# A change to a kernel

A Trainium2 kernel in raw Bass. Each change is traced through the code before it is run; then its result is given, and at the end why.

## The kernel

This version passes the check below. Parts that the changes do not touch are left out, as marked.

~~~python
import math
from contextlib import ExitStack
import numpy as np
import concourse.bass as bass
from concourse import mybir
F32 = mybir.dt.float32
BF16 = mybir.dt.bfloat16
ALU = mybir.AluOpType
ACT = mybir.ActivationFunctionType
AX = mybir.AxisListType
P = 128
BATCH, SEQ, DIM = 8, 1024, 256
KC = DIM // P
TT = SEQ // P
CH = 512
NCH = SEQ // CH
NFFF, LEAVES, NODES, LEAF_W, DEPTH = 3, 16, 15, 64, 4
HID = LEAVES * LEAF_W
HT = HID // P
BIG = 2.0 ** 100
HEADS, HD = 16, 16
PARTS = 4
SETS = BATCH * HEADS // 2
# ... lines 24 to 26 left out
KS = TERMS * HD
KM = KS + 3 * PARTS
RING = 4
STEPS = NCH * TT
SCALE = HD ** -0.5
LN_EPS = 1e-5
# ... lines 33 to 35 left out
    def __init__(self, base):
        self.base, self.at = base, 0
    def take(self, *shape, dt=F32):
        n = int(np.prod(shape))
        words = (n * (2 if dt == BF16 else 4) + 3) // 4
        words = (words + 7) // 8 * 8
        view = self.base[:, self.at:self.at + words]
        self.at += words
        if dt == BF16:
            view = view.bitcast(BF16)
        view = view[:, 0:n]
        if len(shape) > 1:
            names = "abcde"[:len(shape)]
            sizes = {k: v for k, v in zip(names, shape)}
            view = view.rearrange(f"p ({' '.join(names)}) -> p {' '.join(names)}", **sizes)
        return view
class Chain:
    def __init__(self, eng, sem, start=0):
        self.eng, self.sem, self.n = eng, sem, start
    def __call__(self, ins):
        ins.then_inc(self.sem, 1)
        self.n = self.n + 1
        self.eng.wait_ge(self.sem, self.n)
def rstd_newton(nc, link, out, var, guess, tmp):
    link(nc.vector.reciprocal(out, guess))
    link(nc.vector.tensor_tensor(tmp, out, out, ALU.mult))
    link(nc.vector.tensor_tensor(tmp, tmp, var, ALU.mult))
    link(nc.vector.tensor_scalar(tmp, tmp, -0.5, 1.5, ALU.mult, ALU.add))
    link(nc.vector.tensor_tensor(out, out, tmp, ALU.mult))
def ffn_stage(nc, ctx, base, ps, x, w, scratch):
    ar = Arena(base)
# ... lines 67 to 69 left out
    w1 = ar.take(NFFF, KC, HID)
    w2 = ar.take(NFFF, HT, DIM)
# ... lines 72 to 77 left out
    ident = ar.take(P)
# ... lines 79 to 81 left out
    qk = ar.take(2, KC, SEQ)
    v = ar.take(TT, DIM)
    prob = ar.take(2, SEQ)
    probT = ar.take(2, TT, P)
    ffn_out = ar.take(TT, DIM)
# ... lines 87 to 93 stand in the diff
    var_ready, guess_ready, xn_ready = sem("var_ready"), sem("guess_ready"), sem("xn_ready")
# ... lines 95 to 100 stand in the diff
    LINKS = 5 + 1 + 3 * TT
    assert A_PER % 4 == 0 and V_PER % 4 == 0
    units = [(f, c) for f in range(NFFF) for c in range(NCH)]
# ... lines 104 to 112 left out
    v_att = v_first + len(units) * (HT // 2 + 2)
    def bank_a(k):
        return ps[:, (k % 4) * CH:(k % 4) * CH + CH]
# ... lines 116 to 123 stand in the diff
            nc.sync.dma_start(xs, x[0].rearrange("(t p) d -> p t d", p=P)).then_inc(x_in, 16)
            for dst, name in ((nodeT, "nodeT"), (nodeb[0:NFFF * NODES], "nodeb"), (off_leaf, "off_leaf"),
# ... lines 126 to 133 stand in the diff
                sp.wait_ge(ring_a_used, b * A_PER + 2 + 4)
                sp.wait_ge(ring_v_used, b * V_PER + 2 + 4)
                nc.sync.dma_start(scratch["xnT"][b], xnT).then_inc(xnT_out, 16)
                sp.wait_ge(ffn_stored, b * 16)
                nc.sync.dma_start(ffn_out, x[b].rearrange("(t p) d -> p t d", p=P)).then_inc(sum_in, 16)
                sp.wait_ge(ring_v_used, b * V_PER + V_PER + 4)
                nc.sync.dma_start(scratch["ffn"][b].rearrange("(t p) d -> p t d", p=P), ffn_out).then_inc(ffn_stored, 16)
            sp.wait_ge(x_in, 16 * (BATCH + 1))
            sp.wait_ge(xnT_out, 16 * BATCH)
# ... lines 143 to 149 stand in the diff
                    return bank_a(k)
                def take_v(k):
                    pe.wait_ge(ring_v_used, b * V_PER + k + 1)
                    return bank_v(k)
# ... lines 154 to 163 left out
                for c in range(NCH):
                    bank = take_v(v_bits + c)
                    for k in range(KC):
                        last = nc.tensor.matmul(bank[0:NFFF * NODES, :], nodeT[:, k, :],
                                                xnT[:, k, c * CH:(c + 1) * CH], start=k == 0, stop=k == KC - 1)
                    last.then_inc(ring_v_full, 1)
                for c in range(NCH):
                    pe.wait_ge(ring_v_used, b * V_PER + v_bits + c + 1 + 4)
                    nc.tensor.matmul(take_a(a_sel + c), off_count, bits[:, c * CH:(c + 1) * CH],
# ... lines 173 to 178 stand in the diff
                        bank = (take_v if odd else take_a)(k)
                        cols = slice(c * CH, (c + 1) * CH)
                        nc.tensor.matmul(bank, off_leaf[:, f, t, :], bits[:, cols], start=True, stop=False)
                        for kc in range(KC):
                            last = nc.tensor.matmul(bank, w1[:, f, kc, t * P:(t + 1) * P], xnT[:, kc, cols],
                                                    start=False, stop=kc == KC - 1)
                        last.then_inc(ring_v_full if odd else ring_a_full, 1)
# ... lines 186 to 220 left out
                def turn(t):
                    pe.wait_ge(ring_a_used, b * A_PER + a_att + 2 * t + 2 + 4)
                    for h in range(2):
                        bank = take_v(v_prob(t) + h)
                        for q in range(4):
                            kt = 4 * h + q
                            last = nc.tensor.transpose(bank[:, q * P:(q + 1) * P],
                                                       prob[:, t % 2, kt * P:(kt + 1) * P], ident)
# ... lines 229 to 235 stand in the diff
                    last.then_inc(ring_v_full, 1)
                scores(0)
                for t in range(TT):
# ... lines 239 to 250 stand in the diff
                    return bank_a(k)
                act.wait_ge(xnT_out, b * 16)
                for k in range(KC):
                    nc.scalar.activation(xnT[:, k, CH:SEQ], full(k), ACT.Copy).then_inc(ring_a_used, 1)
                for c in range(NCH):
                    nc.scalar.activation(sel[:, c * CH:(c + 1) * CH], full(a_sel + c), ACT.Relu,
                                         scale=-1.0, bias=1.0).then_inc(ring_a_used, 1)
                for u, (f, c) in enumerate(units):
                    for t in range(0, HT, 2):
                        nc.scalar.activation(hid[:, u % 2, t, :], full(a_hid + u * (HT // 2) + t // 2), ACT.Relu,
                                             bias=b1[:, f * HT + t:f * HT + t + 1]).then_inc(ring_a_used, 1)
                act.wait_ge(var_ready, b + 2)
                nc.scalar.activation(guess, var, ACT.Sqrt).then_inc(guess_ready, 1)
                for t in range(TT):
# ... lines 265 to 274 stand in the diff
            def norm_stats(link, bb):
                dve.wait_ge(x_in, bb * 16 + 16)
                for t in range(TT):
                    ins = nc.vector.bn_stats(stats[:, t, :], xs[:, t, :])
                link(ins)
                nc.vector.memset(tmp, 0.0)
                for t in range(TT):
                    ins = nc.vector.bn_aggr(mv[:, t, :], stats[:, t, :])
                link(ins)
                nc.vector.tensor_scalar(var, mv[:, :, 1], LN_EPS, None, ALU.add).then_inc(var_ready, 1)
            def norm_apply(link, bb):
                dve.wait_ge(guess_ready, bb + 1)
                rstd_newton(nc, link, rstd, var, guess, tmp)
                for t in range(TT):
                    ins = nc.vector.tensor_scalar(xn[:, t, :], xs[:, t, :], mv[:, t, 0:1], rstd[:, t:t + 1],
                                                  ALU.subtract, ALU.mult)
                ins.then_inc(xn_ready, 1)
            link0(nc.vector.memset(bits, 1.0))
            nc.vector.memset(rowsum, 0.0).then_inc(ring_a_used, 4)
            nc.vector.memset(rowmax, 0.0).then_inc(ring_v_used, 4)
# ... lines 295 to 301 stand in the diff
                def full(k):
                    dve.wait_ge(ring_v_full, b * V_PER + k + 1)
                    return bank_v(k)
                dve.wait_ge(xnT_out, b * 16)
                for k in range(KC):
                    nc.vector.tensor_copy(xnT[:, k, 0:CH], full(k)).then_inc(ring_v_used, 1)
# ... lines 308 to 333 left out
                def row_max(t):
                    dve.wait_ge(ring_a_full, b * A_PER + a_att + 2 * t + 2)
                    bk = (a_att + 2 * t) % 4 * CH
# ... lines 337 to 342 stand in the diff
                    if t + 1 < TT:
                        row_max(t + 1)
# ... lines 345 to 356 stand in the diff
    rest = ar.take(2, SEQ)
    xnT = ar.take(KC, SEQ)
    wqk = ar.take(KC, 2, P)
# ... lines 360 to 363 left out
    ident = ar.take(P)
# ... lines 365 to 367 left out
    oset = ar.take(TT, P)
# ... lines 369 to 373 left out
    zeros = ar.take(SEQ, dt=BF16)
    lam_in = ar.take(4, HD)
# ... lines 376 to 383 stand in the diff
    slot_in = [sem(f"slot{s}_in") for s in range(RING)]
    oset_stored = sem("oset_stored")
    lam_dots, lam_exps = sem("lam_dots"), sem("lam_exps")
    aux_full, aux_used = sem("aux_full"), sem("aux_used")
    score_full, exp_done = sem("score_full"), sem("exp_done")
    value_done, value_copied, oturned = sem("value_done"), sem("value_copied"), sem("oturned")
    split_ready, oset_ready = sem("split_ready"), sem("oset_ready")
    mparts_ready, shift_ready = sem("mparts_ready"), sem("shift_ready")
    zeros_ready = sem("zeros_ready")
    dchain, pchain = sem("dchain"), sem("pchain")
    score = ps[:, 0:4 * CH].rearrange("p (a b) -> p a b", a=PARTS)
    value_bank = ps[:, 4 * CH:5 * CH]
    AUX = 3
    aux_bank = [ps[:, (5 + n) * CH:(6 + n) * CH] for n in range(AUX)]
# ... lines 398 to 404 stand in the diff
            out += [("v", n) for n in range(len(V_TILES))]
        if step in (1, 2, 3, 4) and s % 2 == 1 and not tail:
            out.append(("qk", step - 1))
        if step == 2 and not (tail and s == 3):
            out.append(("shift", 0))
        if step == 4 and s > 0:
# ... lines 411 to 416 stand in the diff
            out.append(("o", 2))
        return out
    def uses_before(s, step, kind, number, tail=False):
        count = 0
        for s2 in range(RING):
            for step2 in range(STEPS):
                for one in extras(s2, step2, tail):
                    count += 1
                    if (s2, step2, one) == (s, step, (kind, number)):
                        return count
        return count
    MAXIMA = PARTS * TT * NCH
    PROLOGUE = [("qk", 0, n) for n in range(4)] + [("v", 0, n) for n in range(len(V_TILES))] + [("qk", 1, n) for n in range(4)] + \
        [("max", 0, n) for n in range(MAXIMA)] + [("shift", 0, 0)] + [("max", 1, n) for n in range(MAXIMA)]
    PRO = len(PROLOGUE)
    PER_ITER = uses_before(RING, 0, "", 0)
    LAST_V = len(V_TILES) - 1
    assert PER_ITER % AUX == 0
    with nc.Block() as block:
        @block.sync
        def _(sp):
            nc.sync.dma_start(ident, w["ident"]).then_inc(consts_in, 16)
# ... lines 439 to 444 stand in the diff
                nc.sync.dma_start(xnT, scratch["xnT"][t // 4]).then_inc(tile_in, 16)
                nc.sync.dma_start(wqk, w["wqk"][t % 4]).then_inc(tile_in, 16)
                nc.sync.dma_start(wv, w["wv"][t % 4]).then_inc(tile_in, 16)
            def store_split(t):
                sp.wait_ge(split_ready, t * 4 + 4)
# ... lines 450 to 453 left out
            def load_set(t, half, slot):
                for a, parts in enumerate((TERM_Q, TERM_K)):
                    for i, part in enumerate(parts):
                        src = scratch["split"][t, a, part, 64 * half:64 * half + 64, :]
                        nc.sync.dma_start(ring[HD * i:HD * (i + 1), slot, a],
                                          src.rearrange("(j d) t -> d j t", d=HD)).then_inc(slot_in[slot], 16)
# ... lines 460 to 462 left out
            load_set(0, 1, 1)
            sp.wait_ge(aux_used, PROLOGUE.index(("v", 0, LAST_V)) + 1 + AUX)
# ... lines 465 to 471 stand in the diff
                        if not (tail and s == 2):
                            load_set(i * 2 + (s // 2 + 1), 1, (s + 3) % RING)
                        if not tail:
                            sp.wait_ge(aux_used, i * PER_ITER + (PRO + AUX + uses_before(s, 1, "v", LAST_V)))
                            load_tile(i * 2 + (s // 2 + 2))
# ... lines 477 to 488 stand in the diff
                pe.wait_ge(aux_used, k + 1)
            def project_qk(t, number, bank):
                a, c = number // 2, number % 2
                pe.wait_ge(tile_in, t * 48 + 48)
                for kc in range(KC):
                    last = nc.tensor.matmul(aux_bank[bank], wqk[:, kc, a, :], xnT[:, kc, c * CH:(c + 1) * CH],
# ... lines 495 to 532 left out
            def values(i, s, step):
                c, kt = step // TT, step % TT
                pe.wait_ge(exp_done, i * SCORES + (2 * (STEPS * s + step) + 2 + 2))
                if kt == 0:
                    pe.wait_ge(value_copied, i * (2 * RING) + (2 * s + c + 2))
                for j in range(PARTS):
                    last = nc.tensor.matmul(value_bank[32 * j:32 * j + 32, :],
# ... lines 540 to 546 stand in the diff
                    project_qk(n, number, k % AUX)
                elif kind == "v":
                    project_v(number, k % AUX)
# ... lines 550 to 555 left out
            def body(i, tail):
                k = 0
                for s in range(RING):
                    for step in range(STEPS):
# ... lines 560 to 562 left out
                        for n, (kind, number) in enumerate(todo + [("", 0)]):
# ... lines 564 to 577 left out
                            if kind == "v":
                                project_v(number, bank)
                            elif kind == "qk":
# ... lines 581 to 586 stand in the diff
                                if number == 0:
                                    pe.wait_ge(slot_in[(s + 2) % RING], i * 192 + 192 * (1 + (s + 2) // RING))
                                row_scores(number, (s + 2) % RING, bank)
# ... lines 590 to 593 left out
        def _(act):
# ... lines 595 to 600 left out
            def body(i):
                for s in range(RING):
                    for step in range(STEPS):
                        g = STEPS * s + step
                        act.wait_ge(value_done, i * (STEPS * RING) + (g + 1))
                        for h in range(2):
                            act.wait_ge(score_full, i * SCORES + (2 * g + h + 1))
                            nc.scalar.activation(prob[:, step % 2, 2 * h:2 * h + 2, :], score[:, 2 * h:2 * h + 2, :],
                                                 ACT.Exp, scale=SCALE).then_inc(exp_done, 1)
                        if step == TT:
# ... lines 611 to 616 stand in the diff
        @block.gpsimd
        def _(pool):
            def split_rest(t, used):
                for number in range(4):
                    a, c = number // 2, number % 2
                    cols = slice(c * CH, (c + 1) * CH)
                    pool.wait_ge(aux_used, used(number))
                    nc.gpsimd.tensor_tensor(split[:, a, 1, cols], rest[:, a, cols], zeros[:, 0:CH], ALU.add
                                            ).then_inc(pchain, 1)
# ... lines 626 to 633 stand in the diff
                last.then_inc(shift_ready, 1)
            pool.wait_ge(zeros_ready, 1)
# ... lines 636 to 638 left out
            def body(i, tail):
                def used(s, step, kind, number):
                    return i * PER_ITER + (PRO + AUX + uses_before(s, step, kind, number, tail))
# ... lines 642 to 651 stand in the diff
        @block.vector
        def _(dve):
            link = Chain(dve, dchain)
            nc.vector.memset(lam[:, 0:1], 0.0).then_inc(aux_used, AUX)
            nc.vector.memset(sign[:, :, 0], 1.0).then_inc(exp_done, 2)
            nc.vector.memset(sign[:, :, 2], 1.0).then_inc(value_done, 2)
# ... lines 658 to 663 stand in the diff
            dve.wait_ge(lam_loaded, 64)
            for n in range(2):
                link(nc.vector.tensor_tensor(lam_prod, lam_in[:, 2 * n], lam_in[:, 2 * n + 1], ALU.mult))
                ins = nc.vector.tensor_reduce(lam_dot[:, n:n + 1], lam_prod, AX.X, ALU.add)
# ... lines 668 to 675 left out
            def full(k):
                dve.wait_ge(aux_full, k + 1)
# ... lines 678 to 701 left out
            def read_shift(n, bank):
                dve.wait_ge(shift_ready, n)
                nc.vector.tensor_copy(mrow[KS:KM, :], aux_bf16[bank][KS:KM, :]).then_inc(aux_used, 1)
            def read_o(link, i, s, c, k, bank):
                src = aux_bank[bank].rearrange("p (q j d) -> p q j d", q=4, j=PARTS)
                link(nc.vector.reciprocal(linv, src[:, :, :, HD]))
                link(nc.vector.tensor_tensor(linv, linv, sign, ALU.mult))
                nc.vector.tensor_tensor(omul, src[:, :, :, 0:HD], linv.unsqueeze(3).to_broadcast([P, 4, PARTS, HD]),
# ... lines 710 to 716 stand in the diff
            for k, (kind, n, number) in enumerate(PROLOGUE):
                full(k)
                if kind == "qk":
# ... lines 720 to 722 left out
                elif kind == "shift":
                    read_shift(n, k % AUX)
                else:
                    read_max(link, number, k % AUX)
                    if number == MAXIMA - 1:
                        split_max(link, k + 1 + AUX)
# ... lines 729 to 735 stand in the diff
                link = Chain(dve, dchain, i * per_iter + links_before)
                k = 0
                for s in range(RING):
                    for step in range(STEPS):
                        for kind, number in extras(s, step, tail):
                            at = i * PER_ITER + (PRO + k)
# ... lines 742 to 744 left out
                            if kind == "v":
                                read_v(number, (s // 2 + 1) % 2, bank)
                            elif kind == "qk":
# ... lines 748 to 754 stand in the diff
                                if number == MAXIMA - 1:
                                    split_max(link, at + 1 + AUX)
# ... lines 757 to 880 stand in the diff
        side = leaf >> depth & 1
        path.append((cur, side))
# ... lines 883 to 895 left out
def build(nc, args):
    with ExitStack() as ctx:
        scratch = {
# ... lines 899 to 911 stand in the diff
    att = {k[len("L0_attn_"):]: v for k, v in a.items() if k.startswith("L0_attn_")}
    ffn = [{k[len("L0_ffn_q_"):]: v for k, v in a.items() if k.startswith(f"L0_ffn_{f}_")} for f in "qkv"]
    def chunks(m):
        return m.reshape(-1, P, m.shape[1]).transpose(1, 0, 2)
# ... lines 916 to 923 left out
    return {
# ... lines 925 to 927 left out
        "wo": chunks(att["Wo"]),
        "lq1": att["lambda_q1"], "lk1": att["lambda_k1"], "lq2": att["lambda_q2"], "lk2": att["lambda_k2"],
        "gamma": att["gamma"], "beta": att["beta"],
# ... lines 931 to 937 stand in the diff
        "off_count": count.astype(bf16),
        "pick": pick.astype(bf16),
        "ident": np.eye(P, dtype=np.float32),
# ... lines 941 to 946 left out
    arrays, args = {}, {}
    for name, value in laid_out(inputs).items():
        value = np.ascontiguousarray(value)
        arrays[f"in_{name}"] = value
        args[name] = nc.dram_tensor(f"in_{name}", value.shape, mybir.dt.from_np(value.dtype),
                                    kind="ExternalInput").ap()
# ... lines 953 to 956 left out
~~~

## The check

Each version is built for the chip and then run in the instruction-level simulator with its race detector on. The run must end, and the outputs must be finite and agree with the reference within bounds. A version can fail by a data race, a semaphore race, a deadlock, NaN or inf, wrong values, a read of memory that it has not written, or a refusal by the build. The simulator fills memory that was never written with NaN and refuses most reads of bytes that still belong to an earlier tile. The race detector takes semaphore waits and drains, with what follows from them, as order. Queue order serves between TensorE's matmuls and transposes, except in the row-tile case below; on another engine it does not order a compute instruction's write after an earlier compute instruction's read, whatever the distance. It also counts as data races, when nothing orders them, two engines on one PSUM bank and 32-partition quadrant, reads included; two matmuls from different row tiles of one tiling mode into one bank and quadrant; and two Pool instructions in which different Q7 cores both read or both write the same 16 partitions, the cores being counted from each operand's start partition. A wait on an engine's compute instruction covers its earlier compute instructions. Most reads of SBUF or PSUM bytes last written under another tensor's name are refused, padding included.

## Change 1, to the kernel above

~~~diff
--- before.py
+++ after.py
@@ -87,7 +87,7 @@
     stats = ar.take(TT, 6)
     mv = ar.take(TT, 2)
     var, guess, rstd, tmp = ar.take(TT), ar.take(TT), ar.take(TT), ar.take(TT)
-    rowmax, nbias, rowsum, rinv = ar.take(2, 1), ar.take(2, 1), ar.take(2, 1), ar.take(2, 1)
+    rowmax, nbias, rowsum, rinv = ar.take(2, 1), ar.take(2, 1), ar.take(TT, 1), ar.take(2, 1)
     def sem(name):
         return ctx.enter_context(nc.semaphore("f_" + name))
     weights_in, x_in, xnT_out, ffn_stored = sem("weights_in"), sem("x_in"), sem("xnT_out"), sem("ffn_stored")
@@ -95,6 +95,7 @@
     ring_a_full, ring_a_used = sem("ring_a_full"), sem("ring_a_used")
     ring_v_full, ring_v_used = sem("ring_v_full"), sem("ring_v_used")
     sum_in = sem("sum_in")
+    w_in = [sem(f"w{f}_in") for f in range(NFFF)]
     nbias_ready, dchain = sem("nbias_ready"), sem("dchain")
     A_PER = 2 + 2 + NFFF * NCH * HT // 2 + 2 * TT
     V_PER = 2 + 2 + NFFF * NCH * (HT // 2 + 2) + 3 * TT
@@ -116,8 +117,10 @@
     def bank_v(k):
         return ps[:, (4 + k % 4) * CH:(4 + k % 4) * CH + CH]
     def v_prob(t):
-        return v_att + 3 * t
-    N_W = 10
+        return v_att + 2 * t + max(t - 1, 0)
+    def v_value(t):
+        return v_prob(t + 1) + 2 if t < TT - 1 else v_value(t - 1) + 1
+    N_SMALL = 7
     with nc.Block() as block:
         @block.sync
         def _(sp):
@@ -126,8 +129,8 @@
                               (off_count, "off_count"), (ident, "ident"), (b1, "b1"), (b2, "b2")):
                 nc.sync.dma_start(dst, w[name]).then_inc(weights_in, 16)
             for f in range(NFFF):
-                nc.sync.dma_start(w1[:, f], w["w1"][f]).then_inc(weights_in, 16)
-            nc.sync.dma_start(w2, w["w2"]).then_inc(weights_in, 16)
+                nc.sync.dma_start(w1[:, f], w["w1"][f]).then_inc(w_in[f], 16)
+                nc.sync.dma_start(w2[:, f], w["w2"][f]).then_inc(w_in[f], 16)
             with sp.Fori(0, BATCH) as b:
                 sp.wait_ge(xn_ready, b + 1)
                 nc.sync.dma_start(xs, x[(b + 1) % BATCH].rearrange("(t p) d -> p t d", p=P)).then_inc(x_in, 16)
@@ -143,7 +146,7 @@
             sp.wait_ge(ffn_stored, 16 * BATCH)
         @block.tensor
         def _(pe):
-            pe.wait_ge(weights_in, 16 * (N_W + 1))
+            pe.wait_ge(weights_in, 16 * N_SMALL)
             with pe.Fori(0, BATCH) as b:
                 def take_a(k):
                     pe.wait_ge(ring_a_used, b * A_PER + k + 1)
@@ -173,6 +176,7 @@
                                      start=True, stop=True).then_inc(ring_a_full, 1)
                 def hidden(u):
                     f, c = units[u]
+                    pe.wait_ge(w_in[f], 32)
                     for t in range(HT):
                         odd = t % 2
                         k = t // 2 + (v_hid(u) if odd else a_hid + u * (HT // 2))
@@ -229,7 +233,7 @@
                         last.then_inc(ring_v_full, 1)
                 def values(t):
                     pe.wait_ge(ring_v_used, b * V_PER + v_prob(t) + 2 + 4)
-                    bank = take_v(v_prob(t) + 2)
+                    bank = take_v(v_value(t))
                     for kt in range(TT):
                         last = nc.tensor.matmul(bank[:, 0:DIM], probT[:, t % 2, kt, :], v[:, kt, :],
                                                 start=kt == 0, stop=kt == TT - 1)
@@ -239,12 +243,14 @@
                     if t + 1 < TT:
                         scores(t + 1)
                     turn(t)
-                    values(t)
+                    if t > 0:
+                        values(t - 1)
+                values(TT - 1)
         @block.scalar
         def _(act):
             act.wait_ge(var_ready, 1)
             nc.scalar.activation(guess, var, ACT.Sqrt).then_inc(guess_ready, 1)
-            act.wait_ge(weights_in, 16 * (N_W + 1))
+            act.wait_ge(weights_in, 16 * N_SMALL)
             with act.Fori(0, BATCH) as b:
                 def full(k):
                     act.wait_ge(ring_a_full, b * A_PER + k + 1)
@@ -265,10 +271,10 @@
                     full(a_att + 2 * t + 1)
                     act.wait_ge(nbias_ready, b * TT + t + 1)
                     if t >= 2:
-                        act.wait_ge(ring_v_used, b * V_PER + v_prob(t - 2) + 3 + 4)
+                        act.wait_ge(ring_v_used, b * V_PER + v_prob(t - 2) + 2 + 4)
                     bk = (a_att + 2 * t) % 4 * CH
                     nc.scalar.activation(prob[:, t % 2, :], ps[:, bk:bk + SEQ], ACT.Exp, scale=FFN_SCALE,
-                                         bias=nbias[:, t % 2], accum_out=rowsum[:, t % 2]).then_inc(ring_a_used, 2)
+                                         bias=nbias[:, t % 2], accum_out=rowsum[:, t]).then_inc(ring_a_used, 2)
         @block.vector
         def _(dve):
             link0 = Chain(dve, dchain)
@@ -295,7 +301,7 @@
             norm_stats(link0, 0)
             norm_apply(link0, 0)
             n0 = link0.n
-            dve.wait_ge(weights_in, 16 * (N_W + 1))
+            dve.wait_ge(weights_in, 16 * N_SMALL)
             per_batch = 2 + 5 + TT * 2
             with dve.Fori(0, BATCH) as b:
                 link = Chain(dve, dchain, b * per_batch + n0)
@@ -337,6 +343,10 @@
                     link(nc.vector.tensor_reduce(rowmax[:, t % 2], ps[:, bk:bk + SEQ], AX.X, ALU.max))
                     nc.vector.tensor_scalar(nbias[:, t % 2], rowmax[:, t % 2], -FFN_SCALE, None, ALU.mult
                                             ).then_inc(nbias_ready, 1)
+                def value(t):
+                    link(nc.vector.reciprocal(rinv[:, t % 2], rowsum[:, t]))
+                    nc.vector.scalar_tensor_tensor(ffn_out[:, t, :], full(v_value(t))[:, 0:DIM], rinv[:, t % 2],
+                                                   ffn_out[:, t, :], ALU.mult, ALU.add).then_inc(ring_v_used, 1)
                 row_max(0)
                 dve.wait_ge(sum_in, b * 16 + 16)
                 for t in range(TT):
@@ -345,12 +355,12 @@
                     for h in range(2):
                         nc.vector.tensor_copy(probT[:, t % 2, 4 * h:4 * h + 4, :].rearrange("p a b -> p (a b)"),
                                               full(v_prob(t) + h)).then_inc(ring_v_used, 1)
-                    link(nc.vector.reciprocal(rinv[:, t % 2], rowsum[:, t % 2]))
-                    nc.vector.scalar_tensor_tensor(ffn_out[:, t, :], full(v_prob(t) + 2)[:, 0:DIM], rinv[:, t % 2],
-                                                   ffn_out[:, t, :], ALU.mult, ALU.add).then_inc(ring_v_used, 1)
+                    if t > 0:
+                        value(t - 1)
                     if t == 3:
                         norm_apply(link, b + 1)
-def attention_stage(nc, ctx, base, ps, w, scratch):
+                value(TT - 1)
+def attention_stage(nc, ctx, base, ps, w, scratch, out):
     ar = Arena(base)
     ring = ar.take(RING, 2, PARTS, SEQ, dt=BF16)
     split = ar.take(2, 3, SEQ, dt=BF16)
@@ -376,8 +386,11 @@
     lam_prod = ar.take(HD)
     lam_dot, lam_exp, lam = ar.take(2), ar.take(2), ar.take(1)
     sign = ar.take(4, PARTS)
+    proj = OutputGroup(nc, ctx, ar, "a_")
     def sem(name):
         return ctx.enter_context(nc.semaphore("a_" + name))
+    o_zeroed, o_zero_stored, group_in, group_out = (
+        sem("o_zeroed"), sem("o_zero_stored"), sem("group_in"), sem("group_out"))
     consts_in, lam_loaded = sem("consts_in"), sem("lam_loaded")
     tile_in = sem("tile_in")
     split_stored = sem("split_stored")
@@ -398,7 +411,7 @@
     aux_bf16 = [a.bitcast(BF16) for a in aux_bank]
     ITERS = SETS // RING
     SCORES = 2 * STEPS * RING
-    V_TILES = ((0, 3), (3, 6), (6, 8))
+    V_TILES = ((0, TT),)
     def extras(s, step, tail):
         out = []
         if step == 1 and s % 2 == 0 and not (tail and s == 2):
@@ -411,6 +424,8 @@
             out.append(("o", 1))
         if step == 11:
             out.append(("o", 0))
+        if s == 2 and step in (5, 6, 8, 9):
+            out.append(("turn" if step < 8 else "out", step % 5 if step < 8 else step - 8))
         if not (tail and s >= 2):
             out += [("max", 4 * step + n) for n in range(4)]
         if s == RING - 1 and step == STEPS - 1:
@@ -439,6 +454,7 @@
             nc.sync.dma_start(identb, w["identb"]).then_inc(consts_in, 16)
             for s in range(RING):
                 nc.sync.dma_start(ring[KS:KM, s, 1], w["pick"]).then_inc(consts_in, 16)
+            proj.load_consts(nc.sync, w, consts_in)
             for n, name in enumerate(("lq1", "lk1", "lq2", "lk2")):
                 nc.sync.dma_start(lam_in[:, n], w[name].partition_broadcast(P)).then_inc(lam_loaded, 16)
             def load_tile(t):
@@ -465,7 +481,16 @@
             load_tile(1)
             store_split(1)
             load_set(1, 0, 2)
+            sp.wait_ge(o_zeroed, 1)
+            for n in range(4):
+                nc.sync.dma_start(scratch["o"][n].rearrange("t p d -> p t d"), oset[:, 0:4]
+                                  ).then_inc(o_zero_stored, 16)
+            sp.wait_ge(o_zero_stored, 64)
             def body(i, tail):
+                group = (i + (2 * BATCH - 2)) % (2 * BATCH)
+                o_at = i // 2 * 4 + i % 2 + 4
+                if not tail:
+                    group, o_at = sp.snap(group), sp.snap(o_at)
                 for s in range(RING):
                     sp.wait_ge(score_full, i * SCORES + 2 * STEPS * s)
                     if s % 2 == 0:
@@ -477,12 +502,21 @@
                     elif not tail:
                         store_split(i * 2 + (s // 2 + 2))
                         load_set(i * 2 + (s // 2 + 2), 0, (s + 3) % RING)
+                    if s == 1:
+                        sp.wait_ge(proj.y_ready, i * 1)
+                        sp.wait_ge(oset_stored, i * 32)
+                        proj.load(nc.sync, scratch, i, group, group_in)
+                sp.wait_ge(proj.y_ready, i + 1)
+                proj.store(nc.sync, out, group, group_out)
                 sp.wait_ge(oset_ready, i * (2 * RING) + (2 * RING + 2))
-                nc.sync.dma_start(scratch["o"][i].rearrange("t p d -> p t d"), oset).then_inc(oset_stored, 16)
+                for h in range(2):
+                    nc.sync.dma_start(scratch["o"][o_at + 2 * h].rearrange("t p d -> p t d"), oset[:, 4 * h:4 * h + 4]
+                                      ).then_inc(oset_stored, 16)
             with sp.Fori(0, ITERS - 1) as i:
                 body(i, False)
             body(ITERS - 1, True)
-            sp.wait_ge(oset_stored, 16 * ITERS)
+            sp.wait_ge(oset_stored, 32 * ITERS)
+            sp.wait_ge(group_out, 16 * ITERS)
         @block.tensor
         def _(pe):
             def aux(k):
@@ -540,7 +574,7 @@
                                             vaug[:, s // 2, kt, 2 * (s % 2) + j // 2, :], prob[:, step % 2, j, :],
                                             start=kt == 0, stop=kt == TT - 1, tile_position=(0, 32 * j))
                 last.then_inc(value_done, 1)
-            pe.wait_ge(consts_in, 16 * (2 + RING))
+            pe.wait_ge(consts_in, 16 * (2 + RING + 3))
             for k, (kind, n, number) in enumerate(PROLOGUE):
                 aux(k)
                 if kind == "qk":
@@ -581,6 +615,12 @@
                                 project_qk(i * 2 + (s // 2 + 2), number, bank)
                             elif kind == "shift":
                                 turn_shift(i * RING + (s + 1), bank)
+                            elif kind == "turn":
+                                if number == 0:
+                                    pe.wait_ge(group_in, i * 48 + 48)
+                                proj.turn(nc, aux_bank[bank], number, ident).then_inc(aux_full, 1)
+                            elif kind == "out":
+                                proj.project(nc, aux_bank[bank], number).then_inc(aux_full, 1)
                             elif kind == "o":
                                 turn_o(0 if number == 0 else 1, i * RING + (s - 1 if number == 1 else s), bank)
                             else:
@@ -611,6 +651,9 @@
                             copy_values(i, s, 0)
                         if step == 0 and s > 0:
                             copy_values(i, s - 1, 1)
+                        if s == 2 and step == STEPS - 3:
+                            act.wait_ge(proj.var_ready, i + 1)
+                            proj.guess_std(nc)
                 copy_values(i, RING - 1, 1)
             with act.Fori(0, ITERS) as i:
                 body(i)
@@ -626,8 +669,10 @@
                     pool.wait_ge(pchain, t * 4 + (number + 1))
                     nc.gpsimd.tensor_tensor(split[:, a, 2, cols], rest[:, a, cols], split[:, a, 1, cols],
                                             ALU.subtract).then_inc(split_ready, 1)
-            def place_shift(slot, used, splits):
+            def place_shift(slot, used, splits, groups=None):
                 pool.wait_ge(split_ready, splits)
+                if groups is not None:
+                    pool.wait_ge(proj.y_ready, groups)
                 pool.wait_ge(aux_used, used)
                 for j in range(PARTS):
                     last = nc.gpsimd.tensor_tensor(ring[KS:KM, slot, 0, j, :], mrow[KS:KM, :], zeros[KS:KM, :], ALU.add)
@@ -642,10 +687,12 @@
                 for s in range(RING):
                     if not (tail and s == RING - 1):
                         place_shift((s + 1) % RING, used(s, 2, "shift", 0),
-                                    ITERS * 8 if tail else i * 8 + (8 + s // 2 * 4))
+                                    ITERS * 8 if tail else i * 8 + (8 + s // 2 * 4), i * 1)
                     if s % 2 == 1 and not tail:
                         pool.wait_ge(shift_ready, i * RING + (s + 2))
                         split_rest(i * 2 + (s // 2 + 2), lambda number: used(s, 1 + number, "qk", number))
+                pool.wait_ge(group_in, i * 48 + 48)
+                proj.finish_pool(nc, pool, i)
             with pool.Fori(0, ITERS - 1) as i:
                 body(i, False)
             body(ITERS - 1, True)
@@ -658,6 +705,7 @@
             nc.vector.memset(linv, 0.0).then_inc(value_copied, 2)
             nc.vector.memset(omul, 0.0).then_inc(oset_ready, 2)
             nc.vector.memset(zeros, 0.0).then_inc(zeros_ready, 1)
+            nc.vector.memset(oset, 0.0).then_inc(o_zeroed, 1)
             link(nc.vector.memset(vaug, 0.0))
             nc.vector.memset(vaug[:, 0, :, :, HD:HD + 1], 1.0)
             link(nc.vector.memset(vaug[:, 1, :, :, HD:HD + 1], 1.0))
@@ -710,7 +758,7 @@
                                         ALU.mult).then_inc(aux_used, 1)
                 dve.wait_ge(aux_used, k + 1 + AUX)
                 if s == 0 and c == 0:
-                    dve.wait_ge(oset_stored, i * 16)
+                    dve.wait_ge(oset_stored, i * 32)
                 maps = omul.rearrange("p q (h m) d -> p q h m d", m=2)
                 dst = oset[:, 4 * c:4 * c + 4, 32 * s:32 * s + 32].rearrange("p q (h d) -> p q h d", h=2)
                 nc.vector.tensor_tensor(dst, maps[:, :, :, 0], maps[:, :, :, 1], ALU.add).then_inc(oset_ready, 1)
@@ -729,7 +777,7 @@
             links_before = link.n
             def links_in(tail):
                 kinds = [e for s in range(RING) for step in range(STEPS) for e in extras(s, step, tail)]
-                return sum({"qk": 1, "o": 2}.get(kind, 0) for kind, _ in kinds) + \
+                return sum({"qk": 1, "o": 2}.get(kind, 0) for kind, _ in kinds) + OutputGroup.LINKS + \
                     4 * sum(e == ("max", MAXIMA - 1) for e in kinds)
             per_iter = links_in(False)
             def body(i, tail):
@@ -748,7 +796,18 @@
                                 read_qk(link, i * 2 + (s // 2 + 2), number, bank)
                             elif kind == "shift":
                                 read_shift(i * RING + (s + 1), bank)
+                            elif kind == "turn":
+                                proj.read_turned(nc, aux_bank[bank], number).then_inc(aux_used, 1)
+                            elif kind == "out":
+                                if number == 0:
+                                    dve.wait_ge(group_out, i * 16)
+                                proj.read_projected(nc, aux_bank[bank], number).then_inc(aux_used, 1)
+                                if number == 1:
+                                    dve.wait_ge(aux_used, at + 1 + AUX)
+                                    proj.stats(nc, link)
                             elif kind == "o":
+                                if (s, step) == (3, 11):
+                                    proj.normalise(nc, dve, link, i)
                                 read_o(link, i, s - 1 if number == 1 else s, 0 if number == 0 else 1, at, bank)
                             else:
                                 read_max(link, number, bank)
@@ -757,124 +816,142 @@
             with dve.Fori(0, ITERS - 1) as i:
                 body(i, False)
             body(ITERS - 1, True)
-def output_stage(nc, ctx, base, ps, w, scratch, out):
+class OutputGroup:
+    G = 4
+    LINKS = 2 + 5
+    def __init__(self, nc, ctx, ar, prefix):
+        G = self.G
+        self.o_in = ar.take(2, G, P)
+        self.sum_in = ar.take(G, DIM)
+        self.oT = ar.take(G, KC, P)
+        self.y = ar.take(G, DIM)
+        self.wo = ar.take(KC, DIM)
+        self.gamma = ar.take(DIM)
+        self.beta = ar.take(DIM)
+        self.bn = ar.take(G, 6)
+        self.mv = ar.take(G, 2)
+        self.var, self.guess, self.rstd, self.tmp = ar.take(G), ar.take(G), ar.take(G), ar.take(G)
+        def sem(name):
+            return ctx.enter_context(nc.semaphore(prefix + name))
+        self.var_ready, self.guess_ready = sem("var_ready"), sem("guess_ready")
+        self.normal_ready, self.pchain, self.y_ready = sem("normal_ready"), sem("group_pchain"), sem("y_ready")
+    def load_consts(self, sp, w, done):
+        sp.dma_start(self.wo, w["wo"]).then_inc(done, 16)
+        sp.dma_start(self.gamma, w["gamma"].partition_broadcast(P)).then_inc(done, 16)
+        sp.dma_start(self.beta, w["beta"].partition_broadcast(P)).then_inc(done, 16)
+    def tokens(self, a, g):
+        return a.rearrange("b (h t p) d -> (b h) p t d", p=P, t=self.G)[g]
+    def load(self, sp, scratch, at, g, done):
+        for half in range(2):
+            src = scratch["o"].rearrange("(g a) t p d -> g a p t d", a=2)[at][half]
+            sp.dma_start(self.o_in[:, half], src).then_inc(done, 16)
+        sp.dma_start(self.sum_in, self.tokens(scratch["ffn"], g)).then_inc(done, 16)
+    def store(self, sp, out, g, done):
+        sp.dma_start(self.tokens(out, g), self.y).then_inc(done, 16)
+    def turn(self, nc, bank, n, ident):
+        for q in range(2):
+            for kc in range(KC):
+                at = (q * KC + kc) * P
+                last = nc.tensor.transpose(bank[:, at:at + P], self.o_in[:, kc, 2 * n + q], ident)
+        return last
+    def project(self, nc, bank, n):
+        for q in range(2):
+            for kc in range(KC):
+                last = nc.tensor.matmul(bank[:, q * DIM:(q + 1) * DIM], self.oT[:, 2 * n + q, kc], self.wo[:, kc],
+                                        start=kc == 0, stop=kc == KC - 1)
+        return last
+    def read_turned(self, nc, bank, n):
+        return nc.vector.tensor_copy(self.oT[:, 2 * n:2 * n + 2].rearrange("p a b c -> p (a b c)"), bank)
+    def read_projected(self, nc, bank, n):
+        return nc.vector.tensor_copy(self.y[:, 2 * n:2 * n + 2].rearrange("p a b -> p (a b)"), bank)
+    def stats(self, nc, link):
+        for q in range(self.G):
+            ins = nc.vector.bn_stats(self.bn[:, q], self.y[:, q])
+        link(ins)
+        nc.vector.memset(self.tmp, 0.0)
+        for q in range(self.G):
+            ins = nc.vector.bn_aggr(self.mv[:, q], self.bn[:, q])
+        link(ins)
+        nc.vector.tensor_scalar(self.var, self.mv[:, :, 1], LN_EPS, None, ALU.add).then_inc(self.var_ready, 1)
+    def normalise(self, nc, dve, link, n):
+        dve.wait_ge(self.guess_ready, n + 1)
+        rstd_newton(nc, link, self.rstd, self.var, self.guess, self.tmp)
+        for q in range(self.G):
+            ins = nc.vector.tensor_scalar(self.y[:, q], self.y[:, q], self.mv[:, q, 0:1], self.rstd[:, q:q + 1],
+                                          ALU.subtract, ALU.mult)
+        ins.then_inc(self.normal_ready, 1)
+    def guess_std(self, nc):
+        nc.scalar.activation(self.guess, self.var, ACT.Sqrt).then_inc(self.guess_ready, 1)
+    def finish_pool(self, nc, pool, n):
+        pool.wait_ge(self.normal_ready, n + 1)
+        wide = [P, self.G, DIM]
+        nc.gpsimd.tensor_tensor(self.y, self.y, self.gamma.unsqueeze(1).to_broadcast(wide), ALU.mult
+                                ).then_inc(self.pchain, 1)
+        pool.wait_ge(self.pchain, n * 2 + 1)
+        nc.gpsimd.tensor_tensor(self.y, self.y, self.beta.unsqueeze(1).to_broadcast(wide), ALU.add
+                                ).then_inc(self.pchain, 1)
+        pool.wait_ge(self.pchain, n * 2 + 2)
+        nc.gpsimd.tensor_tensor(self.y, self.y, self.sum_in, ALU.add).then_inc(self.y_ready, 1)
+def last_groups_stage(nc, ctx, base, ps, w, scratch, out):
     ar = Arena(base)
-    G = 4
-    o_in = ar.take(2, 2, G, P)
-    f_in = ar.take(2, G, DIM)
-    oT = ar.take(2, G, KC, P)
-    y = ar.take(2, G, DIM)
-    wo = ar.take(KC, DIM)
-    gamma = ar.take(DIM)
-    beta = ar.take(DIM)
     ident = ar.take(P)
-    stats = ar.take(G, 6)
-    mv = ar.take(G, 2)
-    var, guess, rstd, tmp = ar.take(G), ar.take(G), ar.take(G), ar.take(G)
+    groups = [OutputGroup(nc, ctx, ar, f"o{h}_") for h in range(2)]
     def sem(name):
         return ctx.enter_context(nc.semaphore("o_" + name))
-    consts_in = sem("consts_in")
+    consts_in, stored, dchain = sem("consts_in"), sem("stored"), sem("dchain")
     group_in = [sem(f"group{h}_in") for h in range(2)]
-    stored = [sem(f"stored{h}") for h in range(2)]
-    turned, turned_copied, projected = sem("turned"), sem("turned_copied"), sem("projected")
-    var_ready, guess_ready, rest_ready, y_ready = sem("var_ready"), sem("guess_ready"), sem("rest_ready"), sem("y_ready")
-    dchain = sem("dchain")
-    def turn_bank(h, n):
+    turned, turned_read, projected, projected_read = (
+        sem("turned"), sem("turned_read"), sem("projected"), sem("projected_read"))
+    def bank(h, n):
         return ps[:, (4 * h + n) * CH:(4 * h + n + 1) * CH]
-    def out_tile(h, q):
-        at = (4 * h + 2) * CH + q * DIM
-        return ps[:, at:at + DIM]
-    def tokens(a, b, h):
-        return a[b, h * G * P:(h + 1) * G * P, :].rearrange("(t p) d -> p t d", p=P)
     with nc.Block() as block:
         @block.sync
         def _(sp):
-            nc.sync.dma_start(wo, w["wo"]).then_inc(consts_in, 16)
             nc.sync.dma_start(ident, w["ident"]).then_inc(consts_in, 16)
-            nc.sync.dma_start(gamma, w["gamma"].partition_broadcast(P)).then_inc(consts_in, 16)
-            nc.sync.dma_start(beta, w["beta"].partition_broadcast(P)).then_inc(consts_in, 16)
-            def load(b, h):
-                for half in range(2):
-                    src = scratch["o"][b * 2 + half, G * h:G * h + G]
-                    nc.sync.dma_start(o_in[:, h, half], src.rearrange("t p d -> p t d")).then_inc(group_in[h], 16)
-                nc.sync.dma_start(f_in[:, h], tokens(scratch["ffn"], b, h)).then_inc(group_in[h], 16)
-            load(0, 0)
-            load(0, 1)
-            with sp.Fori(0, BATCH) as b:
-                for h in range(2):
-                    sp.wait_ge(y_ready, b * 2 + (h + 1))
-                    nc.sync.dma_start(tokens(out, b, h), y[:, h]).then_inc(stored[h], 16)
-                    load((b + 1) % BATCH, h)
-            for h in range(2):
-                sp.wait_ge(stored[h], 16 * BATCH)
-                sp.wait_ge(group_in[h], 48 * (BATCH + 1))
+            for h, g in enumerate(groups):
+                g.load(nc.sync, scratch, 2 * BATCH + h, 2 * BATCH - 2 + h, group_in[h])
+                g.load_consts(nc.sync, w, consts_in)
+            for h, g in enumerate(groups):
+                sp.wait_ge(g.y_ready, 1)
+                g.store(nc.sync, out, 2 * BATCH - 2 + h, stored)
+            sp.wait_ge(stored, 32)
         @block.tensor
         def _(pe):
-            pe.wait_ge(consts_in, 64)
-            with pe.Fori(0, BATCH) as b:
-                for h in range(2):
-                    pe.wait_ge(group_in[h], b * 48 + 48)
-                    for n in range(2):
-                        for q2 in range(2):
-                            for kc in range(KC):
-                                at = (q2 * KC + kc) * P
-                                last = nc.tensor.transpose(turn_bank(h, n)[:, at:at + P],
-                                                           o_in[:, h, kc, 2 * n + q2], ident)
-                        last.then_inc(turned, 1)
-                    pe.wait_ge(y_ready, b * 2 + h)
-                    for q in range(G):
-                        if q % 2 == 0:
-                            pe.wait_ge(turned_copied, b * 4 + (2 * h + q // 2 + 1))
-                        for kc in range(KC):
-                            last = nc.tensor.matmul(out_tile(h, q), oT[:, h, q, kc], wo[:, kc], start=kc == 0,
-                                                    stop=kc == KC - 1)
-                        if q % 2 == 1:
-                            last.then_inc(projected, 1)
+            pe.wait_ge(consts_in, 16 * 7)
+            for h, g in enumerate(groups):
+                pe.wait_ge(group_in[h], 48)
+                for n in range(2):
+                    g.turn(nc, bank(h, n), n, ident).then_inc(turned, 1)
+            for h, g in enumerate(groups):
+                for n in range(2):
+                    pe.wait_ge(turned_read, 2 * h + n + 1)
+                    g.project(nc, bank(h, 2 + n), n).then_inc(projected, 1)
         @block.scalar
         def _(act):
-            with act.Fori(0, BATCH) as b:
-                for h in range(2):
-                    for n in range(2):
-                        act.wait_ge(turned, b * 4 + (2 * h + n + 1))
-                        nc.scalar.activation(oT[:, h, 2 * n:2 * n + 2], turn_bank(h, n), ACT.Copy
-                                             ).then_inc(turned_copied, 1)
-                    act.wait_ge(var_ready, b * 2 + (h + 1))
-                    nc.scalar.activation(guess, var, ACT.Sqrt).then_inc(guess_ready, 1)
+            for h, g in enumerate(groups):
+                act.wait_ge(g.var_ready, 1)
+                g.guess_std(nc)
         @block.gpsimd
         def _(pool):
-            pool.wait_ge(consts_in, 64)
-            with pool.Fori(0, BATCH) as b:
-                for h in range(2):
-                    pool.wait_ge(group_in[h], b * 48 + 48)
-                    nc.gpsimd.tensor_tensor(f_in[:, h], f_in[:, h], beta.unsqueeze(1).to_broadcast([P, G, DIM]),
-                                            ALU.add).then_inc(rest_ready, 1)
+            pool.wait_ge(consts_in, 16 * 7)
+            for h, g in enumerate(groups):
+                pool.wait_ge(group_in[h], 48)
+                g.finish_pool(nc, pool, 0)
         @block.vector
         def _(dve):
-            dve.wait_ge(consts_in, 64)
-            per_batch = 2 * (2 + 5 + 2)
-            with dve.Fori(0, BATCH) as b:
-                link = Chain(dve, dchain, b * per_batch)
-                for h in range(2):
-                    for q in range(G):
-                        dve.wait_ge(projected, b * 4 + (2 * h + q // 2 + 1))
-                        ins = nc.vector.bn_stats(stats[:, q], out_tile(h, q))
-                    link(ins)
-                    nc.vector.memset(tmp, 0.0)
-                    for q in range(G):
-                        ins = nc.vector.bn_aggr(mv[:, q], stats[:, q])
-                    link(ins)
-                    nc.vector.tensor_scalar(var, mv[:, :, 1], LN_EPS, None, ALU.add).then_inc(var_ready, 1)
-                    dve.wait_ge(guess_ready, b * 2 + (h + 1))
-                    rstd_newton(nc, link, rstd, var, guess, tmp)
-                    dve.wait_ge(stored[h], b * 16)
-                    for q in range(G):
-                        ins = nc.vector.tensor_scalar(y[:, h, q], out_tile(h, q), mv[:, q, 0:1], rstd[:, q:q + 1],
-                                                      ALU.subtract, ALU.mult)
-                    link(ins)
-                    link(nc.vector.tensor_tensor(y[:, h], y[:, h], gamma.unsqueeze(1).to_broadcast([P, G, DIM]),
-                                                 ALU.mult))
-                    dve.wait_ge(rest_ready, b * 2 + (h + 1))
-                    nc.vector.tensor_tensor(y[:, h], y[:, h], f_in[:, h], ALU.add).then_inc(y_ready, 1)
+            link = Chain(dve, dchain)
+            for h, g in enumerate(groups):
+                for n in range(2):
+                    dve.wait_ge(turned, 2 * h + n + 1)
+                    g.read_turned(nc, bank(h, n), n).then_inc(turned_read, 1)
+            for h, g in enumerate(groups):
+                for n in range(2):
+                    dve.wait_ge(projected, 2 * h + n + 1)
+                    g.read_projected(nc, bank(h, 2 + n), n).then_inc(projected_read, 1)
+                dve.wait_ge(projected_read, 2 * h + 2)
+                g.stats(nc, link)
+            for g in groups:
+                g.normalise(nc, dve, link, 0)
 def leaf_path(leaf):
     cur, path = 0, []
     for depth in range(DEPTH - 1, -1, -1):
@@ -899,13 +976,13 @@
             "xnT": nc.dram_tensor("scratch_xnT", [BATCH, P, KC, SEQ], F32, kind="Internal").ap(),
             "ffn": nc.dram_tensor("scratch_ffn", [BATCH, SEQ, DIM], F32, kind="Internal").ap(),
             "split": nc.dram_tensor("scratch_split", [SETS // 2, 2, 3, P, SEQ], BF16, kind="Internal").ap(),
-            "o": nc.dram_tensor("scratch_o", [SETS // RING, TT, P, P], F32, kind="Internal").ap(),
+            "o": nc.dram_tensor("scratch_o", [4 * (BATCH + 1), TT // 2, P, P], F32, kind="Internal").ap(),
         }
         base = ctx.enter_context(nc.sbuf_tensor("arena", [P, 52800], F32))
         ps = ctx.enter_context(nc.psum_tensor("psum", [P, 8 * CH], F32))
         ffn_stage(nc, ctx, base, ps, args["x"], args, scratch)
-        attention_stage(nc, ctx, base, ps, args, scratch)
-        output_stage(nc, ctx, base, ps, args, scratch, args["out"])
+        attention_stage(nc, ctx, base, ps, args, scratch, args["out"])
+        last_groups_stage(nc, ctx, base, ps, args, scratch, args["out"])
 def laid_out(inputs):
     bf16 = mybir.dt.np(BF16)
     a = {k: np.asarray(v) for k, v in inputs.items()}
@@ -931,7 +1008,7 @@
         "nodeT": chunks(np.concatenate([p["node_w"].T for p in ffn], 1)),
         "nodeb": np.concatenate([p["node_b"] for p in ffn])[:, None],
         "w1": np.stack([chunks(p["w1"].transpose(1, 0, 2).reshape(DIM, HID)) for p in ffn]),
-        "w2": np.stack([chunks(p["w2"].reshape(HID, DIM)) for p in ffn], 1),
+        "w2": np.stack([chunks(p["w2"].reshape(HID, DIM)) for p in ffn]),
         "b1": np.concatenate([p["b1"].reshape(HT, P).T for p in ffn], 1),
         "b2": b2,
         "off_leaf": unit.astype(bf16),
~~~

### Trace

1. The diff in order.
 - FFN: `rowsum` grows to TT columns. `w_in[f]` takes w1 and w2, and `N_SMALL = 7`. `v_prob` and `v_value` renumber the V ring. PE runs `values(t - 1)` after `turn(t)`, and DVE runs `value(t - 1)`. ACT's wait on `ring_v_used` becomes `+ 2 + 4`.
 - Attention: `proj` buffers and semaphores, plus `o_zeroed`, `o_zero_stored`, `group_in`, `group_out`. `V_TILES` becomes one tile, and "turn"/"out" extras come at s 2, steps 5, 6, 8, 9. `scratch["o"]` is zeroed first and then stored in halves. SP, PE, ACT, Pool and DVE each get group work.
 - Output: two last groups; scratch "o" has 36 rows; the host w2 layout changes.

2. Weight counts. Seven small loads (nodeT, nodeb, off_leaf, off_count, ident, b1, b2) give 112 = `16 * N_SMALL`. `hidden(u)` waits `w_in[f] >= 32`, the full count of both DMAs. The new w2 host shape is (3, P, HT, DIM), and `w2[:, f]` takes `w["w2"][f]`. Closed.

3. V ring numbering. `v_prob` is 0, 2, 5, 8, ... and `v_value(0) = 4`, `v_value(1) = 7`. `v_prob(7) = 20`, `v_value(6) = 22`, `v_value(7) = 23`. That makes 24 = 3*TT slots. PE order is turn0, turn1, values0, turn2, values1, and so on to values7; DVE reads in the same order.

4. FFN reuse.
 - probT[t%2] is rewritten after `full(v_prob(t))`, which PE signals after values(t-2); matmuls complete in program order by the Trainium skill's TensorE page. Ordered.
 - prob[t%2] is rewritten after `v_prob(t - 2) + 2 + 4`, when both copies of turn(t-2) are done.
 - rinv[t%2] is rewritten after a link later than the read two turns back: `row_max` in most turns, and value(6)'s reciprocal for value(7).
 - The links stay at 2 + 5 + 16 per batch.
 - Turn(3) takes slot 8 and needs slot 4, which DVE frees in its turn 1. No cycle.

5. Extras count. Non-tail: v 2, qk 8, shift 4, o 3 + 4 + 1, turn/out 4, max 256, so 282, and 282 % 3 = 0. The old count was 6 + 8 + 4 + 8 + 256 = 282. PRO is 4 + 1 + 4 + 64 + 1 + 64 = 138. The width of `wv` is not printed; four heads of 16 make 64 columns, and 8 * 64 = 512 fills one bank.

6. Constants and links. consts_in: ident, identb, 4 picks and 3 of proj = 9 = `2 + RING + 3`. Pool's gamma and beta are covered through `normal_ready`, which follows from PE's wait. Stats has 2 links and newton 5 = LINKS.

7. Scratch rows. i=0 stores rows 4 and 6, i=1 stores 5 and 7. i=2 loads rows 4 and 5 after `oset_stored >= 64`. i=15 stores 33 and 35. The last stage loads rows 32..35. Groups 14 and 15 are first written from zero rows and rewritten later, after `group_out >= 256`. Values are consistent, and all row indices are below 36.

8. The zero store. DVE: `nc.vector.memset(oset, 0.0).then_inc(o_zeroed, 1)`. SP: `sp.wait_ge(o_zeroed, 1)`, then four DMAs read `oset[:, 0:4]`, each with `.then_inc(o_zero_stored, 16)`. Only SP waits `o_zero_stored, 64`. Who holds DVE back from rewriting oset? The first `read_o` with s=0, c=0 comes at iteration 0, step 11, and writes `oset[:, 0:4, 0:32]`. Its guard is `dve.wait_ge(oset_stored, i * 32)`, which is 0 at i=0 and passes at once. The bytes overlap those the four DMAs read.

9. Could another path order them? It must pass through something SP issues after its wait for 64.
 - In iteration 0 at s=0, SP then issues `load_set(1, 1, 3)` and `load_tile(2)`.
 - PE's maxima at s=0 wait on slot `(0 + 2) % 4 = 2`, at 192. That was filled by `load_set(1, 0, 2)`, issued before `sp.wait_ge(o_zeroed, 1)`.
 - The v extra at step 1 needs tile 1, also loaded before.
 - Slot 3 is first needed by maxima at s=1, and tile 2 by the extras at s=1. The group load comes at s == 1 and is consumed at s=2.
 - ACT waits on `value_done`, `score_full` and, at step 8, `oset_ready`; Pool's s=0 work waits on splits, aux_used and a `y_ready` count that is 0 here. None of these comes from the later SP work.
 
 The Trainium skill's DMA page says nothing but the completion semaphore orders DMAs, so slot 2's loads do not cover the later zero stores. The lines left out predate the new semaphore and cannot name it. The DMA read and the DVE write are unordered.

10. oT in the tail. PE's "out" has no wait of its own for `read_turned`. In a middle trip, eight maxima lie between turn 1 and out 0, so `aux(k)`, which covers uses up to k-3, covers it. In the tail at s=2 there are no maxima, and the uses run shift, o1, turn0, turn1, out0, out1, o0. If the omitted PE lines use only `aux(k)`, out0 waits for o1, while turn0's copy into oT is use k-2. out1 waits for turn0 while it needs turn1. `exp_done` and `value_copied` come from ACT, which does not wait for those DVE copies. A second unordered pair, resting on omitted lines 564-577 having no tighter wait.

11. y and sum_in. y is rewritten after `group_out >= i * 16`; stats follows `aux_used >= at + 1 + AUX`. sum_in and o_in are reloaded after `y_ready >= i`, which follows Pool's add and, through it, PE's turns. Closed.

12. Hangs. ACT at s=2, step 13 waits `var_ready`; DVE sends it after out 1 at step 9, which PE issues without needing ACT's later steps. SP's end wait on `y_ready` needs `normalise` at (3, 11) and Pool's work, whose loads SP has already issued. No cycle. Space cannot be totalled, as sizes are left out; growth is about 20 KiB per partition.

13. Weighing. Step 9's pair occurs in iteration 0 and lacks order on every schedule. Step 10's would come in the last iteration. The values should come out right by timing, since the stores normally finish long before step 11, so the detector is expected to be what stops the run: a data race on `oset`.

Verdict before the run: it fails with a data race (chance of passing: 14 in 100).

### Result

The version failed with a data race.

~~~text
RaceCondition: Single-core race (core 0)
WRITE(arena) without proper synchronization with prior op READ(arena) that updates a_o_zero_stored to 64, but this WRITE only waited on a_o_zero_stored >= 0. The prior op is SDMA packets on HWDGE queue of SP (qSPDynamicHW) engines 0,1,2,3,4,5,6,7,8,9,10,11,12,13,14,15 (#108 on engine 0).
Prior Instruction I-1742 :  SP DMACopy out=[dt.float32@scratch_o_set+196608:[[128, 128], [16384, 4], [1, 128]]] in=[dt.float32@arena_set+31824:[[52800, 128], [128, 4], [1, 128]]] queue=qSPDynamicHW mode=Copy oob_is_err=True cce_op=AluOpType.bypass single_packet=False ant_dge_precooked=True  update:S[a_o_zero_stored]+=16
Current Instruction I-7343 : DVE TensorTensor wait:S[a_oset_stored]>=R[DVE_tmp_7340] out=[dt.float32@arena_set+31824:[[52800, 128], [128, 4], [1, 32]]] in=[dt.float32@arena_set+31552:[[52800, 128], [32, 8], [1, 16]], dt.float32@arena_set+31568:[[52800, 128], [32, 8], [1, 16]]] op=AluOpType.add  update:S[a_oset_ready]++1
~~~

## Trying a fix

Step 8 found it: I-1742 is a zero store behind `a_o_zero_stored` 64, I-7343 the first `read_o` add, whose `a_oset_stored` wait is 0. DVE needs the 64 there. Step 10's tail gap on `oT` likely exists; PE's "out" needs its own wait on the matching "turn" copy.

~~~diff
--- before.py
+++ after.py
@@ -621,4 +621,5 @@
                                 proj.turn(nc, aux_bank[bank], number, ident).then_inc(aux_full, 1)
                             elif kind == "out":
+                                pe.wait_ge(aux_used, i * PER_ITER + (PRO + AUX + uses_before(s, 5 + number, "turn", number, tail)))
                                 proj.project(nc, aux_bank[bank], number).then_inc(aux_full, 1)
                             elif kind == "o":
@@ -759,4 +760,5 @@
                 dve.wait_ge(aux_used, k + 1 + AUX)
                 if s == 0 and c == 0:
+                    dve.wait_ge(o_zero_stored, 64)
                     dve.wait_ge(oset_stored, i * 32)
                 maps = omul.rearrange("p q (h m) d -> p q h m d", m=2)
~~~

All four zero stores add up to 64, and SP issues them after prologue work only, so DVE's wait ends and every later `oset` write follows. PE's wait counts uses through the matching "turn", already issued two or more uses earlier, so no cycle arises. No space or count changes. The remaining risk is another race or a numeric fault that the first stop hid, chiefly around left-out lines. Chance of passing: 80 in 100.

The patched version passed the check.

The run confirms that the two added waits build, end and give right values in the simulator; it was not run on a chip. DVE's wait for 64 cures the `oset` race for the check; after the first trip it is already met. PE's wait guards `oT`, a gap guessed from left-out lines that no run showed or tested alone, so it may be surplus.

## Why change 1 failed

The rule that decides the case: once a DMA's full completion count has arrived, its data has landed (the Trainium skill's DMA page) and it has finished with its bytes, and for the race detector an engine that rewrites them must be ordered after that. Before the change no DMA read `oset` ahead of the first trip, so a guard worth 0 there was enough.

For this pair a chip's output would survive. Rows 0 to 3 feed only iterations 0 and 1, whose groups 14 and 15 `last_groups_stage` rewrites after `group_out` reaches 256; the real contents of `oset` are only read.

On a chip. Only the checker objects to this; by the code and the pages no harm to the result on a chip follows (not run).

The trace in hindsight. Steps 8 and 9 decided it: the guard worth 0 at i=0, and the search for a path through SP's later work. The result settles that no left-out line ordered the `oset` pair.

Step 10 rested on left-out lines, and no run reported its pair. Its count holds: in the tail, `aux(k)` for out 0 covers uses up to o1, at k-3, while turn 0 is k-2. The gap is likely real. The patched version closes it with PE's wait before `proj.project`, counted through the matching turn.

To carry over. When a prologue DMA reads a buffer that a loop later rewrites, check that the writing engine waits for that DMA's full count, or for something that is itself ordered after that count; a per-iteration guard multiplied by i is 0 in the first trip and covers nothing.
